# A change to a kernel

A Trainium2 kernel in raw Bass. Each change is traced through the code before it is run; then its result is given, and at the end why.

## The inputs

The reference program's inputs, by name, type and shape:

~~~text
x: float32 [8, 128, 128]
ctx_1024: float32 [8, 128, 128]
g_xattn: float32 [1]
g_ffn: float32 [1]
L0_xattn_Wq: float32 [128, 128]
L0_xattn_bq: float32 [128]
L0_xattn_Wk: float32 [128, 128]
L0_xattn_bk: float32 [128]
L0_xattn_Wv: float32 [128, 128]
L0_xattn_bv: float32 [128]
L0_xattn_Wo: float32 [128, 128]
L0_xattn_bo: float32 [128]
L0_ffn_gate_w: float32 [16, 128]
L0_ffn_gate_bias: float32 [16]
L0_ffn_w1: float32 [16, 96, 128]
L0_ffn_w2: float32 [16, 128, 96]
L0_ffn_w3: float32 [16, 96, 128]
L0_ffn_ws1: float32 [96, 128]
L0_ffn_ws2: float32 [128, 96]
L0_ffn_ws3: float32 [96, 128]
~~~

## The kernel

This version passes the check below. Parts that the changes do not touch are left out, as marked.

~~~python
from contextlib import ExitStack
import numpy as np
import concourse.bass as bass
from concourse import mybir
F32 = mybir.dt.float32
F32R = mybir.dt.float32r
BF16 = mybir.dt.bfloat16
ALU = mybir.AluOpType
ACT = mybir.ActivationFunctionType
AX_X = mybir.AxisListType.X
B, S, D = 8, 128, 128
H = 16
DK = D // H
NT = B * S
# ... lines 15 to 20 stand in the diff
TOP_G, TOP_E = 2, 4
SCALE = 2.5
EPS = 1e-5
PARTS = 3
SLOTS = {"q": (0, 0, 0, 1, 1, 2), "k": (0, 1, 2, 0, 1, 0)}
NS = len(SLOTS["q"])
KROWS = NS * DK
MROWS = KROWS + PARTS
NBLK = NE * NI // 128 + 1
SENT, MASKED, TAKEN = -3e38, -1e38, 3e38
def rows_of(k):
    return (NE * NI, NE * NI + NI) if k == 0 else ((k - 1) * 128, k * 128)
def flamingo(nc, x, k_pack, ctxT1, w_pack, vectors, w13T, w2T, out):
    with ExitStack() as stack:
        def sb(name, shape, dt=F32):
# ... lines 36 to 43 stand in the diff
        xb_sb = sb("xb_sb", [128, B, D])
        xn_sb = sb("xn_sb", [128, B, D])
# ... lines 46 to 52 stand in the diff
        gb_sb, gates = vec_sb[:, 2 * D:2 * D + NE], vec_sb[:, 2 * D + NE:2 * D + NE + 2]
        tg = sb("tg", [128, 2])
        w13_sb = sb("w13_sb", [128, 2, NE * NI + NI])
        w13hi = sb("w13hi", [128, 2, NE * NI + NI], F32R)
        w13lo = sb("w13lo", [128, 2, NE * NI + NI], F32R)
# ... lines 58 to 66 stand in the diff
        PT = sb("PT", [128, 2, H, S])
        negmax = sb("negmax", [128, 2, HP])
        maxrest = sb("maxrest", [128, 2, HP])
        maxpart = sb("maxpart", [128, 2, PARTS, HP], BF16)
        mT_sb = sb("mT_sb", [2 * PARTS * HP, 2, S], BF16)
        OA = sb("OA", [128, 4 * S])
        rden = sb("rden", [128, H])
        on_sb = sb("on_sb", [128, H, DK])
        onT = sb("onT", [128, S])
        stats = sb("stats", [128, B, 6])
        mv = sb("mv", [128, B, 2])
        lnv, rstd = sb("lnv", [128, B]), sb("rstd", [128, B])
        nt = sb("nt", [128, 3, B])
        x2T = sb("x2T", [128, HT])
        x2hi = [sb(f"x2hi{h}", [128, HT], F32R) for h in range(NHALF)]
        x2lo = [sb(f"x2lo{h}", [128, HT], F32R) for h in range(NHALF)]
        eneg = sb("eneg", [128, HB, NE])
        score = sb("score", [128, HB, NE])
# ... lines 85 to 90 left out
        masked = sb("masked", [128, HB, NE + TOP_E])
        top8 = sb("top8", [128, HB, 8])
        taken = sb("taken", [128, HB, NE + TOP_E])
        wsel = sb("wsel", [128, HB, NE])
        wsum = sb("wsum", [128, 3, HB])
        comb = sb("comb", [128, HB, NE])
        combrest = sb("combrest", [128, HB, NE])
        combpart = sb("combpart", [128, HB, PARTS, NE], BF16)
        combT = [sb(f"combT{h}", [PARTS * NE, HT], BF16) for h in range(NHALF)]
        sel = sb("sel", [PARTS * NE, NE, NI], BF16)
        hact = PT[:, 0, 0:12, :].rearrange("p (i c) q -> p i (c q)", i=3)
        silu = PT[:, 1, 0:8, :].rearrange("p (i c) q -> p i (c q)", i=2)
        su = PT[:, 1, 8:16, :].rearrange("p (i c) q -> p i (c q)", i=2)
# ... lines 104 to 111 stand in the diff
        ident_ready, bident_ready, consts = sem("ident_ready"), sem("bident_ready"), sem("consts")
        vpad_ready, kones = sem("vpad_ready"), sem("kones")
        xb_ready, sel_ready, wsplit = sem("xb_ready"), sem("sel_ready"), sem("wsplit")
        pool_step, dve_step = sem("pool_step"), sem("dve_step")
# ... lines 116 to 123 stand in the diff
        s1_done, max_read = sem("s1_done"), sem("max_read")
        parts_done, mt_done, mt_copied = sem("parts_done"), sem("mt_done"), sem("mt_copied")
        m_in = [sem("m_in0"), sem("m_in1")]
        s2_done, exp_done, pv_done, oa_ready = (sem("s2_done"), sem("exp_done"), sem("pv_done"),
                                                sem("oa_ready"))
        ot_done, on_ready, onT_done, onT_ready = (sem("ot_done"), sem("on_ready"), sem("onT_done"),
                                                  sem("onT_ready"))
        wo_done, x2_done = sem("wo_done"), sem("x2_done")
        x2T_ps, x2T_copied, x2hi_ready, x2lo_ready = (sem("x2T_ps"), sem("x2T_copied"),
                                                      sem("x2hi_ready"), sem("x2lo_ready"))
        logit_done, eneg_ready, comb_ready = sem("logit_done"), sem("eneg_ready"), sem("comb_ready")
        combT_ps, combT_ready = sem("combT_ps"), sem("combT_ready")
        g_done, u_done, c_done = sem("g_done"), sem("u_done"), sem("c_done")
        silu_done, u_read, h_done = sem("silu_done"), sem("u_read"), sem("h_done")
        hhi_done, hlo_done, hy_done = sem("hhi_done"), sem("hlo_done"), sem("hy_done")
# ... lines 139 to 150 stand in the diff
            return s - s // NBLK
        def wait_u_read(eng, s):
            if s >= 0 and s % NBLK:
# ... lines 154 to 185 stand in the diff
                for ph in range(2):
                    n = PARTS * HP
                    sp.dma_start(QS[h][64 * ph + KROWS:64 * ph + MROWS, :, ts],
                                 mT_sb[n * ph:n * ph + n, b % 2, :]).then_inc(m_in[b % 2], 16)
            for h in range(NHALF):
                sp.wait_ge(out_ready, h + 1)
                sp.dma_start(out[HB * h:HB * h + HB].rearrange("b s d -> s b d"),
                             o_sb[:, HB * h:HB * h + HB, :]).then_inc(out_sent, 16)
            sp.wait_ge(out_sent, 16 * NHALF)
        @block.gpsimd
        def _(pool):
            steps = [0]
            def step(ins):
                steps[0] += 1
                ins.then_inc(pool_step, 1)
                pool.wait_ge(pool_step, steps[0])
            step(pool.memset(identF[:, :], 0.0))
            pool.affine_select(out=identF[:, :], in_=identF[:, :], compare_op=ALU.not_equal, fill=1.0,
                               base=0, pattern=[[-1, 128]], channel_multiplier=1).then_inc(ident_ready, 1)
            pool.memset(KS[1][:, :, :].bitcast(F32), ONES2).then_inc(kones, 1)
            pool.wait_ge(ident_ready, 1)
            pool.tensor_copy(identB[:, :], identF[:, :]).then_inc(bident_ready, 1)
            step(pool.memset(v_pad[:, :, :, :], 0.0))
            pool.memset(v_pad[:, :, :, DK:DK + 1], 1.0).then_inc(vpad_ready, 1)
            pool.memset(masked[:, :, NE:NE + TOP_E], SENT).then_inc(consts, 1)
# ... lines 211 to 214 left out
            pool.wait_ge(vec_in, 16)
            pool.wait_ge(tanh_ready, 1)
            step(pool.tensor_scalar(bo_sb, bo_sb, tg[:, 0:1], None, ALU.mult))
            pool.wait_ge(x0_in, 16)
            pool.wait_ge(x1_in, 16)
            pool.tensor_tensor(xb_sb[:, :, :], x_sb[:, :, :],
# ... lines 221 to 227 stand in the diff
            step(pool.memset(sel[:, :, :], 0.0))
            for p in range(PARTS):
                ins = pool.affine_select(out=sel[:, :, :], in_=sel[:, :, :], compare_op=ALU.not_equal,
                                         fill=1.0, base=-NE * p, pattern=[[-1, NE], [0, NI]],
                                         channel_multiplier=1)
                if p < PARTS - 1:
                    step(ins)
                else:
                    ins.then_inc(sel_ready, 1)
            pool.wait_ge(w2_in, 32)
            pool.tensor_copy(w2hi[0:NI, 0, :], w2_sb[0:NI, 0, :])
            step(pool.tensor_copy(w2hi[:, 1:NBLK, :], w2_sb[:, 1:NBLK, :]))
            pool.tensor_tensor(w2lo[0:NI, 0, :], w2_sb[0:NI, 0, :], w2hi[0:NI, 0, :].bitcast(F32),
                               ALU.subtract)
            pool.tensor_tensor(w2lo[:, 1:NBLK, :], w2_sb[:, 1:NBLK, :],
                               w2hi[:, 1:NBLK, :].bitcast(F32), ALU.subtract).then_inc(wsplit, 1)
            def low_x2(h):
                pool.wait_ge(x2T_copied, h + 1)
                pool.wait_ge(x2hi_ready, h + 1)
                pool.tensor_tensor(x2lo[h][:, :], x2T[:, :], x2hi[h][:, :].bitcast(F32),
                                   ALU.subtract).then_inc(x2lo_ready, 1)
            low_x2(0)
            for s in range(2 * NBLK):
                r = rows_of(s % NBLK)
# ... lines 252 to 255 left out
                pool.tensor_tensor(hlo[0:n, s % 3, :], hact[0:n, s % 3, :],
                                   hhi[0:n, s % 3, :].bitcast(F32), ALU.subtract).then_inc(hlo_done, 1)
                if s == X2T_AT + 1:
                    low_x2(1)
        @block.scalar
        def _(act):
# ... lines 262 to 298 stand in the diff
            def move_maxima(b):
                act.wait_ge(mt_done, b + 1)
                if b >= 2:
                    act.wait_ge(m_in[b % 2], 32 * (b // 2))
                act.activation(mT_sb[:, b % 2, :], mT_ps, ACT.Copy).then_inc(mt_copied, 1)
            def exponentials(b, c):
                act.wait_ge(s2_done, 2 * b + c + 1)
                if b >= 2 and c == 0:
                    act.wait_ge(pv_done, b - 1)
                act.activation(PT[:, b % 2, :, :].rearrange("k (p h) q -> k p h q", p=2)
                               [:, :, 4 * c:4 * c + 4, :].rearrange("k p h q -> k p (h q)"),
                               ps[:, S2B:S2B + 2, :], ACT.Exp, scale=DK ** -0.5).then_inc(exp_done, 1)
            def move_values(b):
# ... lines 312 to 314 left out
                act.activation(OA[:, :], bank(OB), ACT.Copy).then_inc(oa_ready, 1)
            def move_onT(b):
                act.wait_ge(onT_done, b + 1)
                if b:
                    act.wait_ge(wo_done, b)
                act.activation(onT[:, :], bank(OB, S), ACT.Copy).then_inc(onT_ready, 1)
            def move_x2T(h):
                act.wait_ge(x2T_ps, h + 1)
                act.activation(x2hi[h][:, :], bank(MB), ACT.Copy).then_inc(x2hi_ready, 1)
# ... lines 324 to 326 left out
                act.activation(x2T[:, :], bank(MB), ACT.Copy).then_inc(x2T_copied, 1)
            def sigmoid_exp(h):
                act.wait_ge(logit_done, h + 1)
                act.activation(eneg[:, :, :], ps[:, MB, 0:HB * NE].rearrange("p (t e) -> p t e", e=NE),
                               ACT.Exp, scale=-1.0).then_inc(eneg_ready, 1)
            def move_combT(h):
                act.wait_ge(combT_ps, h + 1)
                act.activation(combT[h][:, :], combT_bank, ACT.Copy).then_inc(combT_ready, 1)
            for i in range(B + 3):
                if 1 <= i <= B:
# ... lines 337 to 354 stand in the diff
                n = r[1] - r[0]
                act.wait_ge(g_done, s + 1)
                wait_u_read(act, s - 2)
                act.activation(silu[0:n, s % 2, :], ps[0:n, GB + s % 2, :],
                               ACT.Silu).then_inc(silu_done, 1)
            def high_h(s):
                r = rows_of(s % NBLK)
# ... lines 362 to 365 left out
                act.activation(hhi[0:n, s % 3, :], hact[0:n, s % 3, :], ACT.Copy).then_inc(hhi_done, 1)
            def move_yT(h):
                act.wait_ge(hy_done, NBLK * (h + 1))
                if h:
                    act.wait_ge(y_ps, h)
                act.activation(yT[:, :], bank(YB), ACT.Copy).then_inc(yT_ready, 1)
            for s in range(2 * NBLK):
# ... lines 373 to 383 left out
                if s == NBLK + DOWN_LAG:
                    move_yT(0)
            high_h(2 * NBLK - 1)
            move_yT(1)
        @block.vector
        def _(dve):
            steps = [0]
            def step(ins):
                steps[0] += 1
                ins.then_inc(dve_step, 1)
                dve.wait_ge(dve_step, steps[0])
            dve.memset(KS[0][:, :, :].bitcast(F32), ONES2).then_inc(kones, 1)
            def ln_stats(src, b):
                return dve.bn_stats(stats[:, b, :], src[:, b, :])
            def ln_variance(cols):
                for b in range(cols.start, cols.stop):
# ... lines 400 to 439 stand in the diff
            def ln_all_stats(cols):
                for b in range(cols.start, cols.stop):
                    ins = ln_stats(x_sb, b)
# ... lines 443 to 467 stand in the diff
                if b:
                    dve.wait_ge(mt_done, b)
                step(dve.tensor_copy(maxpart[:, :, 0, :], negmax[:, :, :]))
                step(dve.tensor_tensor(maxrest[:, :, :], negmax[:, :, :], maxpart[:, :, 0, :],
                                       ALU.subtract))
                step(dve.tensor_copy(maxpart[:, :, 1, :], maxrest[:, :, :]))
                dve.tensor_tensor(maxpart[:, :, 2, :], maxrest[:, :, :], maxpart[:, :, 1, :],
                                  ALU.subtract).then_inc(parts_done, 1)
            def normalize(b):
                o = bank(TB).rearrange("q (h r) -> q h r", r=32)
# ... lines 478 to 480 left out
                step(dve.reciprocal(rden[:, :], o[:, :, DK]))
                if b:
                    dve.wait_ge(onT_done, b)
                dve.tensor_tensor(on_sb[:, :, :], o[:, :, 0:DK],
                                  rden[:, :].unsqueeze(2).broadcast_to([128, H, DK]),
                                  ALU.mult).then_inc(on_ready, 1)
            def residual(b):
# ... lines 488 to 494 stand in the diff
            def route_scores(h):
                dve.wait_ge(eneg_ready, h + 1)
                step(dve.tensor_scalar(eneg[:, :, :], eneg[:, :, :], 1.0, None, ALU.add))
                step(dve.reciprocal(score[:, :, :], eneg[:, :, :]))
                step(dve.tensor_tensor(biased[:, :, :], score[:, :, :],
                                       gb_sb.unsqueeze(1).broadcast_to([128, HB, NE]), ALU.add))
# ... lines 501 to 508 left out
                step(dve.tensor_tensor(gtop[:, 4, :], gtop[:, 0, :], gtop[:, 3, :], ALU.add))
            def route_groups():
                gs = gtop[:, 4, :].rearrange("p (t g) -> p t g", g=NG)
                other = gs.unsqueeze(2).broadcast_to([128, HB, NG, NG])
# ... lines 513 to 528 left out
            def route_top():
                for t in range(HB):
                    ins = dve.max(top8[:, t, :], masked[:, t, :])
                step(ins)
                step(dve.memset(top8[:, :, TOP_E:8], SENT))
                for t in range(HB):
                    ins = dve.match_replace(taken[:, t, :], top8[:, t, :], masked[:, t, :], TAKEN)
                step(ins)
            def route_weights(h):
                step(dve.scalar_tensor_tensor(wsel[:, :, :], taken[:, :, 0:NE], TAKEN / 2,
                                              score[:, :, :], ALU.is_ge, ALU.mult))
                step(dve.tensor_reduce(wsum[:, 0, :], wsel[:, :, :], AX_X, ALU.add))
                step(dve.tensor_scalar(wsum[:, 1, :], wsum[:, 0, :], 1e-20, None, ALU.add))
                step(dve.reciprocal(wsum[:, 2, :], wsum[:, 1, :]))
                step(dve.scalar_tensor_tensor(comb[:, :, :], wsel[:, :, :], SCALE,
                                              wsum[:, 2, :].unsqueeze(2).broadcast_to([128, HB, NE]),
# ... lines 545 to 547 left out
                step(dve.tensor_copy(combpart[:, :, 0, :], comb[:, :, :]))
                step(dve.tensor_tensor(combrest[:, :, :], comb[:, :, :], combpart[:, :, 0, :],
                                       ALU.subtract))
# ... lines 551 to 572 stand in the diff
                    route_groups()
                if i == HB + 5:
# ... lines 575 to 581 stand in the diff
                n = r[1] - r[0]
                dve.wait_ge(silu_done, s + 1)
                dve.wait_ge(u_done, s + 1)
# ... lines 585 to 587 left out
                if k == 0:
                    dve.tensor_tensor(hact[0:n, s % 3, :], silu[0:n, s % 2, :], ps[0:n, UB + s % 2, :],
                                      ALU.mult).then_inc(h_done, 1)
                else:
                    if s >= 2:
                        dve.wait_ge(h_done, s - 1)
                    dve.tensor_tensor(su[:, s % 2, :], silu[:, s % 2, :], ps[:, UB + s % 2, :],
# ... lines 595 to 597 left out
                    dve.tensor_tensor(hact[:, s % 3, :], su[:, s % 2, :], ps[:, CB + s % 2, :],
                                      ALU.mult).then_inc(h_done, 1)
            def finish(h):
                dve.wait_ge(y_ps, h + 1)
                dve.scalar_tensor_tensor(o_sb[:, HB * h:HB * h + HB, :].rearrange("p b d -> p (b d)"),
                                         bank(MB), tg[:, 1:2],
                                         x2_sb[:, HB * h:HB * h + HB, :].rearrange("p b d -> p (b d)"),
                                         ALU.mult, ALU.add).then_inc(out_ready, 1)
            for s in range(2 * NBLK):
# ... lines 607 to 615 left out
                if s == NBLK + DOWN_LAG + 1:
                    finish(0)
            finish(1)
        @block.tensor
        def _(pe):
# ... lines 621 to 673 stand in the diff
                    pe.wait_ge(exp_done, n)
                for i in range(4):
                    for ph in range(2):
                        hp = 4 * c + i
                        rows = slice(64 * ph, 64 * ph + MROWS)
                        ins = matmul(ps[:, S2B + ph, i * S:(i + 1) * S], KS[h][rows, hp, ts],
                                     QS[h][rows, hp, ts])
                ins.then_inc(s2_done, 1)
            def transpose_maxima(b):
# ... lines 683 to 689 stand in the diff
                    pe.wait_ge(on_ready, b - 2)
                pe.transpose(mT_ps, maxpart[:, :, :, :].rearrange("q p r h -> q (p r h)"),
                             identB[:, :]).then_inc(mt_done, 1)
            def values(b):
                pe.wait_ge(exp_done, 2 * b + 2)
# ... lines 695 to 701 stand in the diff
                        ins = matmul(ps[32 * j:32 * j + 32, OB, g * S:(g + 1) * S],
                                     v_pad[:, b, head, :], PT[:, b % 2, head, :])
                ins.then_inc(pv_done, 1)
            def transpose_values(b):
                pe.wait_ge(oa_ready, b + 1)
                pe.wait_ge(mt_copied, min(b + 3, B))
                if b:
                    pe.wait_ge(on_ready, b)
                for g in range(4):
                    ins = pe.transpose(ps[:, TB, g * S:(g + 1) * S], OA[:, g * S:(g + 1) * S],
                                       identF[:, :])
                ins.then_inc(ot_done, 1)
            def transpose_normalized(b):
                pe.wait_ge(on_ready, b + 1)
                pe.transpose(bank(OB, S), on_sb[:, :, :].rearrange("q h d -> q (h d)"),
# ... lines 717 to 725 stand in the diff
                for b in range(HB * h, HB * h + HB):
                    pe.wait_ge(xn_ready, B + b + 1)
                    ins = pe.transpose(ps[:, MB, (b % HB) * S:(b % HB + 1) * S], xn_sb[:, b, :],
                                       identF[:, :])
                ins.then_inc(x2T_ps, 1)
            def logits(h):
                pe.wait_ge(x2T_copied, h + 1)
                pe.wait_ge(x2hi_ready, h + 1)
                for t in range(HB):
                    ins = matmul(ps[:, MB, t * NE:(t + 1) * NE], x2T[:, t * S:(t + 1) * S], gw_sb)
                ins.then_inc(logit_done, 1)
            def transpose_comb(h):
                pe.wait_ge(comb_ready, h + 1)
                for t in range(HB):
# ... lines 740 to 768 stand in the diff
                return matmul(o, wlo, hi, start=False, stop=stop)
            def up(s):
                h, k = divmod(s, NBLK)
                r = rows_of(k)
                n = r[1] - r[0]
                cols = slice(*r)
# ... lines 775 to 780 left out
                split_product(ps[0:n, GB + s % 2, :], w13hi[:, 0, cols], w13lo[:, 0, cols],
                              x2hi[h][:, :], x2lo[h][:, :]).then_inc(g_done, 1)
                wait_u_read(pe, s - 2)
                split_product(ps[0:n, UB + s % 2, :], w13hi[:, 1, cols], w13lo[:, 1, cols],
# ... lines 785 to 796 left out
            def down(s):
# ... lines 798 to 806 left out
                split_product(bank(YB), w2hi[0:n, k, :], w2lo[0:n, k, :], hhi[0:n, s % 3, :],
                              hlo[0:n, s % 3, :], start=(k == 0), stop=(k == NBLK - 1)).then_inc(hy_done, 1)
            def transpose_y(h):
# ... lines 810 to 812 left out
                for t in range(HB):
                    ins = pe.transpose(ps[:, MB, t * D:(t + 1) * D], yT[:, t * S:(t + 1) * S],
                                       identF[:, :])
                ins.then_inc(y_ps, 1)
            for s in range(2 * NBLK + DOWN_LAG):
                if s < 2 * NBLK:
# ... lines 819 to 825 left out
                if s == COMBT_AT:
                    transpose_comb(1)
                if s == NBLK + DOWN_LAG + 1:
# ... lines 829 to 834 stand in the diff
           L0_xattn_Wv, L0_xattn_bv, L0_xattn_Wo, L0_xattn_bo, L0_ffn_gate_w, L0_ffn_gate_bias,
           L0_ffn_w1, L0_ffn_w2, L0_ffn_w3, L0_ffn_ws1, L0_ffn_ws2, L0_ffn_ws3):
    import concourse.bacc as bacc
    from concourse.bass_utils import run_bass_kernel_spmd
    def column(a):
        return np.asarray(a).reshape(D, 1)
    def side_by_side(*arrays):
        return np.ascontiguousarray(np.concatenate([np.asarray(a) for a in arrays], -1))
    def features_first(w, shared):
        return np.concatenate([np.asarray(w).reshape(NE * NI, D), np.asarray(shared)], 0).T
    ctxT = np.asarray(ctx_1024).reshape(NT, D).T
    w2 = np.transpose(np.asarray(L0_ffn_w2), (0, 2, 1)).reshape(NE * NI, D)
    w1, w3 = features_first(L0_ffn_w1, L0_ffn_ws1), features_first(L0_ffn_w3, L0_ffn_ws3)
# ... lines 848 to 855 stand in the diff
        "w13T": np.ascontiguousarray(np.stack([w1, w3], 1)),
        "w2T": np.ascontiguousarray(np.concatenate([w2, np.asarray(L0_ffn_ws2).T], 0)),
    }
    nc = bacc.Bacc("TRN2", target_bir_lowering=False, num_devices=1)
    args = [nc.dram_tensor(f"in_{n}", a.shape, mybir.dt.from_np(a.dtype), kind="ExternalInput").ap()
            for n, a in arrays.items()]
    out = nc.dram_tensor("out", (B, S, D), F32, kind="ExternalOutput").ap()
# ... lines 863 to 865 left out
~~~

## The check

Each version is built for the chip and then run in the instruction-level simulator with its race detector on. The run must end, and the outputs must be finite and agree with the reference within bounds. A version can fail by a data race, a semaphore race, a deadlock, NaN or inf, wrong values, a read of memory that it has not written, or a refusal by the build. The simulator fills memory that was never written with NaN and refuses most reads of bytes that still belong to an earlier tile.

## Change 1, to the kernel above

~~~diff
--- before.py
+++ after.py
@@ -15,6 +15,9 @@
 NHALF = 2
 HB = B // NHALF
 HT = NT // NHALF
+QT = NT // 4
+NQ = NT // QT
+QB = QT // S
 HP = H // 2
 NE, NI, NG = 16, 96, 4
 EG = NE // NG
@@ -36,8 +39,8 @@
             return stack.enter_context(nc.sbuf_tensor(name, shape, dt))
         def sem(name):
             return stack.enter_context(nc.semaphore(name))
-        k_sb = sb("k_sb", [128, D + 2 + HT])
-        ctx1_sb = sb("ctx1_sb", [128, HT])
+        k_sb = sb("k_sb", [128, D + 2 + QT])
+        ctx1_sb = sb("ctx1_sb", [128, NT - QT])
         w_sb = sb("w_sb", [128, 3 * D + NE])
         vec_sb = sb("vec_sb", [128, 2 * D + NE + 2])
         x_sb = sb("x_sb", [128, B, D])
@@ -46,7 +49,6 @@
         xnT = sb("xnT", [128, NT])
         x2_sb = sb("x2_sb", [128, B, D])
         wk_sb, bk_sb, bq_sb = k_sb[:, 0:D], k_sb[:, D:D + 1], k_sb[:, D + 1:D + 2]
-        ctx_sb = [k_sb[:, D + 2:D + 2 + HT], ctx1_sb[:, :]]
         wq_sb, wv_sb, wo_sb = w_sb[:, 0:D], w_sb[:, D:2 * D], w_sb[:, 2 * D:3 * D]
         gw_sb = w_sb[:, 3 * D:3 * D + NE]
         bv_sb, bo_sb = vec_sb[:, 0:D], vec_sb[:, D:2 * D]
@@ -58,9 +60,8 @@
         w2_sb = sb("w2_sb", [128, NBLK, D])
         w2hi, w2lo = sb("w2hi", [128, NBLK, D], F32R), sb("w2lo", [128, NBLK, D], F32R)
         identF, identB = sb("identF", [128, 128]), sb("identB", [128, 128], BF16)
-        full = sb("full", [128, HT])
-        rest = sb("rest", [128, HT])
-        part = {"q": sb("qpart", [128, NS, HT], BF16), "k": sb("kpart", [128, NS, HT], BF16)}
+        rest = sb("rest", [128, 2, QT])
+        part = {"q": sb("qpart", [128, 2, NS, QT], BF16), "k": sb("kpart", [128, 2, NS, QT], BF16)}
         QS = [sb(f"QS{h}", [128, HP, HT], BF16) for h in range(NHALF)]
         KS = [sb(f"KS{h}", [128, HP, HT], BF16) for h in range(NHALF)]
         v_pad = sb("v_pad", [128, B, H, 32])
@@ -104,8 +105,8 @@
         hhi, hlo = sb("hhi", [128, 3, HT], F32R), sb("hlo", [128, 3, HT], F32R)
         yT = sb("yT", [128, HT])
         o_sb = xb_sb
-        scr = {t: [nc.dram_tensor(f"scr_{t}{h}", [H * DK, NS * HT], BF16, kind="Internal").ap()
-                   for h in range(NHALF)] for t in "qk"}
+        scr = {t: [nc.dram_tensor(f"scr_{t}{c}", [H * DK, NS * QT], BF16, kind="Internal").ap()
+                   for c in range(NQ)] for t in "qk"}
         ps = stack.enter_context(nc.psum_tensor("ps", [128, 8, 512], F32))
         x0_in, x1_in, kp_in, ctx1_in = sem("x0_in"), sem("x1_in"), sem("kp_in"), sem("ctx1_in")
         w_in, vec_in, w13_in, w2_in = sem("w_in"), sem("vec_in"), sem("w13_in"), sem("w2_in")
@@ -116,8 +117,8 @@
         tanh_ready = sem("tanh_ready")
         kproj, qproj, vproj = sem("kproj"), sem("qproj"), sem("vproj")
         proj_moved, slots_ready = sem("proj_moved"), sem("slots_ready")
-        scr_out = {t: [sem(f"scr_out_{t}{h}") for h in range(NHALF)] for t in "qk"}
-        stacked = {t: [sem(f"stacked_{t}{h}") for h in range(NHALF)] for t in "qk"}
+        scr_out = {t: [sem(f"scr_out_{t}{c}") for c in range(NQ)] for t in "qk"}
+        stacked = {t: [sem(f"stacked_{t}{c}") for c in range(NQ)] for t in "qk"}
         var_ready, rstd_guess = sem("var_ready"), sem("rstd_guess")
         xn_ready, xnT_ps, xnT_ready = sem("xn_ready"), sem("xnT_ps"), sem("xnT_ready")
         v_ready = sem("v_ready")
@@ -139,12 +140,16 @@
         yT_ready, y_ps, out_ready, out_sent = (sem("yT_ready"), sem("y_ps"), sem("out_ready"),
                                                sem("out_sent"))
         block = stack.enter_context(nc.Block())
-        S1B, S2B, OB, TB, YB, MB = 0, 2, 4, 5, 6, 7
+        S1B, S2B, OB, TB, YB, MB = (0, 6), 2, 4, 5, 6, 7
         GB, UB, CB = 0, 2, 4
         mT_ps = ps[0:2 * PARTS * HP, TB, 0:S // 2].bitcast(BF16)
         combT_bank = ps[0:PARTS * NE, MB, 0:HT // 2].bitcast(BF16)
         def bank(n, cols=512):
             return ps[:, n, 0:cols]
+        def ctxT(first, n):
+            if first < QT:
+                return k_sb[:, D + 2 + first:D + 2 + first + n]
+            return ctx1_sb[:, first - QT:first - QT + n]
         def tok(b):
             return b // HB, slice((b % HB) * S, (b % HB + 1) * S)
         def routed(s):
@@ -154,32 +159,44 @@
                 eng.wait_ge(u_read, routed(s))
             elif s >= 0:
                 eng.wait_ge(h_done, s + 1)
-        PROJ = [("k", 0), ("q", 0), ("k", 1), ("q", 1)]
+        PROJ = [(t, c) for c in range(NQ) for t in "kq"]
+        PROJ_BANK = {("k", 0): 0, ("q", 0): 1, ("k", 1): 4, ("q", 1): 5, ("k", 2): 3, ("q", 2): 4}
+        def proj_ps(t, c):
+            cols = slice(QT * (c == 3), QT * (c == 3) + QT)
+            return ps[:, PROJ_BANK[t, min(c, 2)], cols]
+        def gather(eng, n):
+            t, c = PROJ[n]
+            dst = QS if t == "q" else KS
+            cols = slice(QT * (c % 2), QT * (c % 2) + QT)
+            eng.wait_ge(scr_out[t][c], 16)
+            if t == "k":
+                eng.wait_ge(kones, 2)
+            for ph in range(2):
+                src = scr[t][c][HP * DK * ph:HP * DK * (ph + 1), :]
+                eng.dma_start(dst[c // 2][64 * ph:64 * ph + KROWS, :, cols],
+                              src.rearrange("(h d) (s t) -> (d s) h t", d=DK, s=NS)
+                              ).then_inc(stacked[t][c], 16)
         @block.sync
         def _(sp):
-            sp.dma_start(x_sb[:, 0:HB, :], x[0:HB].rearrange("b s d -> s b d")).then_inc(x0_in, 16)
+            sp.dma_start(x_sb[:, 0:QB, :], x[0:QB].rearrange("b s d -> s b d")).then_inc(x0_in, 16)
             sp.dma_start(k_sb[:, :], k_pack).then_inc(kp_in, 16)
-            sp.dma_start(x_sb[:, HB:B, :], x[HB:B].rearrange("b s d -> s b d")).then_inc(x1_in, 16)
+            sp.dma_start(x_sb[:, QB:B, :], x[QB:B].rearrange("b s d -> s b d")).then_inc(x1_in, 16)
             sp.dma_start(ctx1_sb[:, :], ctxT1).then_inc(ctx1_in, 16)
             def spread(n):
-                t, h = PROJ[n]
+                t, c = PROJ[n]
                 sp.wait_ge(slots_ready, n + 1)
-                sp.dma_start(scr[t][h], part[t][:, :, :].rearrange("p s t -> p (s t)"))\
-                    .then_inc(scr_out[t][h], 16)
-            def gather(n):
-                t, h = PROJ[n]
-                dst = QS if t == "q" else KS
-                sp.wait_ge(scr_out[t][h], 16)
-                if t == "k":
-                    sp.wait_ge(kones, 2)
-                for ph in range(2):
-                    src = scr[t][h][HP * DK * ph:HP * DK * (ph + 1), :]
-                    sp.dma_start(dst[h][64 * ph:64 * ph + KROWS, :, :],
-                                 src.rearrange("(h d) (s t) -> (d s) h t", d=DK, s=NS)
-                                 ).then_inc(stacked[t][h], 16)
-            for n in range(len(PROJ)):
+                sp.dma_start(scr[t][c], part[t][:, c % 2, :, :].rearrange("p s t -> p (s t)"))\
+                    .then_inc(scr_out[t][c], 16)
+            spread(0)
+            spread(1)
+            gather(sp, 0)
+            spread(2)
+            gather(sp, 1)
+            spread(3)
+            gather(sp, 2)
+            gather(sp, 3)
+            for n in range(4, len(PROJ)):
                 spread(n)
-                gather(n)
             for b in range(B):
                 h, ts = tok(b)
                 sp.wait_ge(mt_copied, b + 1)
@@ -221,7 +238,7 @@
                                bo_sb.unsqueeze(1).broadcast_to([128, B, D]),
                                ALU.add).then_inc(xb_ready, 1)
             for i in range(2):
-                pool.wait_ge(w13_in, 16)
+                pool.wait_ge(w13_in, 16 * (i + 1))
                 step(pool.tensor_copy(w13hi[:, i, :], w13_sb[:, i, :]))
                 pool.tensor_tensor(w13lo[:, i, :], w13_sb[:, i, :], w13hi[:, i, :].bitcast(F32),
                                    ALU.subtract).then_inc(wsplit, 1)
@@ -262,37 +279,39 @@
             act.dma_start(w_sb[:, :], w_pack).then_inc(w_in, 16)
             act.dma_start(vec_sb[:, :], vectors.partition_broadcast(128)).then_inc(vec_in, 16)
             act.preload_act_table_set("natural_log_exp_and_others")
-            def move_projection(n, bias, proj_done, count, bank_no):
-                t, h = PROJ[n]
-                act.wait_ge(proj_done, count)
-                if n:
-                    act.wait_ge(slots_ready, n)
-                act.activation(full[:, :], bank(bank_no), ACT.Identity, bias=bias)
-                if n >= 2:
-                    act.wait_ge(scr_out[t][0], 16)
-                act.activation(part[t][:, 0, :], bank(bank_no), ACT.Identity,
-                               bias=bias).then_inc(proj_moved, 1)
+            def first_part(n):
+                t, c = PROJ[n]
+                act.wait_ge(kproj if t == "k" else qproj, min(c, 2) + 1)
+                if c >= 2:
+                    act.wait_ge(scr_out[t][c - 2], 16)
+                if c == 3:
+                    act.wait_ge(slots_ready, n - 1)
+                act.activation(part[t][:, c % 2, 0, :], proj_ps(t, c), ACT.Identity,
+                               bias=bk_sb if t == "k" else bq_sb).then_inc(proj_moved, 1)
             def guess_rstd(n, cols):
                 act.wait_ge(var_ready, n + 1)
                 act.activation(lnv[:, cols], nt[:, 0, cols], ACT.Ln).then_inc(rstd_guess, 1)
                 act.wait_ge(rstd_guess, 2 * n + 1)
                 act.activation(rstd[:, cols], lnv[:, cols], ACT.Exp, scale=-0.5).then_inc(rstd_guess, 1)
-            def move_xnT(h):
-                act.wait_ge(xnT_ps, h + 1)
-                act.activation(xnT[:, HT * h:HT * h + HT], bank(2 + h), ACT.Copy).then_inc(xnT_ready, 1)
-            guess_rstd(0, slice(0, HB))
+            def move_xnT(n):
+                cols = XN_COLS[n]
+                act.wait_ge(xnT_ps, n + 1)
+                act.activation(xnT[:, cols], bank(2 + n % 2, cols.stop - cols.start),
+                               ACT.Copy).then_inc(xnT_ready, 1)
+            guess_rstd(0, slice(0, QB))
+            act.dma_start(w13_sb[:, 0, :], w13T[:, 0, :]).then_inc(w13_in, 16)
             act.wait_ge(kp_in, 16)
-            move_projection(0, bk_sb, kproj, 1, 0)
             move_xnT(0)
-            guess_rstd(1, slice(HB, B))
-            move_projection(1, bq_sb, qproj, 1, 4)
+            first_part(0)
+            guess_rstd(1, slice(QB, B))
+            first_part(1)
+            first_part(2)
             move_xnT(1)
-            move_projection(2, bk_sb, kproj, 2, 1)
-            move_projection(3, bq_sb, qproj, 2, 5)
-            act.dma_start(w13_sb[:, :, :], w13T).then_inc(w13_in, 16)
-            act.dma_start(w2_sb[:, 1:NBLK, :],
-                          w2T[0:NE * NI, :].rearrange("(k p) n -> p k n", p=128)).then_inc(w2_in, 16)
-            act.dma_start(w2_sb[0:NI, 0, :], w2T[NE * NI:NE * NI + NI, :]).then_inc(w2_in, 16)
+            first_part(3)
+            move_xnT(2)
+            for n in range(4, len(PROJ)):
+                first_part(n)
+            act.dma_start(w13_sb[:, 1, :], w13T[:, 1, :]).then_inc(w13_in, 16)
             act.wait_ge(vec_in, 16)
             act.activation(tg[:, :], gates, ACT.Tanh).then_inc(tanh_ready, 1)
             act.preload_act_table_set("natural_log_exp_and_others")
@@ -337,18 +356,24 @@
                     move_maxima(i - 1)
                 if i == HB + 3:
                     guess_rstd(2, slice(0, HB))
+                if 2 <= i < B + 2:
+                    exponentials(i - 2, 0)
                 if i >= 3:
                     move_values(i - 3)
                 if i == HB + 4:
                     move_x2T(0)
                 if 2 <= i < B + 2:
-                    exponentials(i - 2, 0)
+                    exponentials(i - 2, 1)
                 if i >= 3:
                     move_onT(i - 3)
-                if 2 <= i < B + 2:
-                    exponentials(i - 2, 1)
                 if i == HB + 4:
                     sigmoid_exp(0)
+                if i == 2:
+                    for n in range(4, len(PROJ)):
+                        gather(act, n)
+                    act.dma_start(w2_sb[:, 1:NBLK, :], w2T[0:NE * NI, :]
+                                  .rearrange("(k p) n -> p k n", p=128)).then_inc(w2_in, 16)
+                    act.dma_start(w2_sb[0:NI, 0, :], w2T[NE * NI:NE * NI + NI, :]).then_inc(w2_in, 16)
             guess_rstd(3, slice(HB, B))
             def silus(s):
                 r = rows_of(s % NBLK)
@@ -400,40 +425,41 @@
                     ins = dve.bn_aggr(mv[:, b, :], stats[:, b, :])
                 step(ins)
                 dve.tensor_scalar(nt[:, 0, cols], mv[:, cols, 1], EPS, None, ALU.add).then_inc(var_ready, 1)
-            def ln_apply(n, src, cols):
+            def ln_refine(n, cols):
                 dve.wait_ge(rstd_guess, 2 * n + 2)
                 step(dve.tensor_tensor(nt[:, 1, cols], rstd[:, cols], rstd[:, cols], ALU.mult))
                 step(dve.scalar_tensor_tensor(nt[:, 2, cols], nt[:, 1, cols], -0.5, nt[:, 0, cols],
                                               ALU.mult, ALU.mult))
                 step(dve.scalar_tensor_tensor(nt[:, 1, cols], nt[:, 2, cols], 1.5, rstd[:, cols],
                                               ALU.add, ALU.mult))
+            def ln_apply(src, cols):
                 for b in range(cols.start, cols.stop):
                     dve.tensor_scalar(xn_sb[:, b, :], src[:, b, :], mv[:, b, 0:1], nt[:, 1, b:b + 1],
                                       ALU.subtract, ALU.mult).then_inc(xn_ready, 1)
             def split(n):
-                t, h = PROJ[n]
-                p = part[t]
+                t, c = PROJ[n]
+                p, left = part[t][:, c % 2, :, :], rest[:, n % 2, :]
                 dve.wait_ge(proj_moved, n + 1)
-                if n:
-                    dve.wait_ge(slots_ready, n)
+                if n >= 2:
+                    dve.wait_ge(slots_ready, n - 1)
+                step(dve.scalar_tensor_tensor(left, proj_ps(t, c), bk_sb if t == "k" else bq_sb,
+                                              p[:, 0, :], ALU.add, ALU.subtract))
                 if t == "q":
-                    step(dve.tensor_tensor(rest[:, :], full[:, :], p[:, 0, :], ALU.subtract))
-                    dve.tensor_copy(p[:, 1:3, :], p[:, 0:1, :].broadcast_to([128, 2, HT]))
-                    step(dve.tensor_copy(p[:, 3, :], rest[:, :]))
+                    step(dve.tensor_copy(p[:, 3, :], left))
+                    dve.tensor_copy(p[:, 1:3, :], p[:, 0:1, :].broadcast_to([128, 2, QT]))
                     dve.tensor_copy(p[:, 4, :], p[:, 3, :])
-                    last = dve.tensor_tensor(p[:, 5, :], rest[:, :], p[:, 3, :], ALU.subtract)
+                    last = dve.tensor_tensor(p[:, 5, :], left, p[:, 3, :], ALU.subtract)
                 else:
-                    step(dve.tensor_tensor(rest[:, :], full[:, :], p[:, 0, :], ALU.subtract))
-                    step(dve.tensor_copy(p[:, 1, :], rest[:, :]))
+                    step(dve.tensor_copy(p[:, 1, :], left))
                     dve.tensor_copy(p[:, 3:5, :], p[:, 0:2, :])
                     dve.tensor_copy(p[:, 5, :], p[:, 0, :])
-                    last = dve.tensor_tensor(p[:, 2, :], rest[:, :], p[:, 1, :], ALU.subtract)
+                    last = dve.tensor_tensor(p[:, 2, :], left, p[:, 1, :], ALU.subtract)
                 last.then_inc(slots_ready, 1)
             def move_v(n):
                 dve.wait_ge(vproj, n + 1)
                 dve.tensor_tensor(
                     v_pad[:, HB * n:HB * n + HB, :, 0:DK],
-                    bank(6 + n).rearrange("p (b h d) -> p b h d", b=HB, d=DK),
+                    bank(OB).rearrange("p (b h d) -> p b h d", b=HB, d=DK),
                     bv_sb.rearrange("p (h d) -> p h d", d=DK).unsqueeze(1)
                     .broadcast_to([128, HB, H, DK]), ALU.add).then_inc(v_ready, 1)
             lo4, hi4 = slice(0, HB), slice(HB, B)
@@ -443,25 +469,26 @@
                 step(ins)
                 ln_variance(cols)
             dve.wait_ge(x0_in, 16)
-            ln_all_stats(lo4)
+            ln_all_stats(slice(0, QB))
+            ln_refine(0, slice(0, QB))
+            ln_apply(x_sb, slice(0, QB))
             dve.wait_ge(x1_in, 16)
-            ln_all_stats(hi4)
-            ln_apply(0, x_sb, lo4)
+            ln_all_stats(slice(QB, B))
+            dve.wait_ge(kp_in, 16)
             split(0)
-            ln_apply(1, x_sb, hi4)
+            ln_refine(1, slice(QB, B))
+            ln_apply(x_sb, slice(QB, 2 * QB))
             split(1)
             split(2)
-            dve.wait_ge(vec_in, 16)
-            dve.wait_ge(vpad_ready, 1)
-            move_v(0)
-            split(3)
-            move_v(1)
+            ln_apply(x_sb, slice(2 * QB, B))
+            for n in range(3, len(PROJ)):
+                split(n)
             def maxima(b, c):
                 dve.wait_ge(s1_done, 2 * b + c + 1)
                 if b and c == 0:
                     dve.wait_ge(parts_done, b)
                 dve.tensor_reduce(negmax[:, :, 4 * c:4 * c + 4],
-                                  ps[:, S1B:S1B + 2, :].rearrange("q p (h k) -> q p h k", k=S),
+                                  ps[:, S1B[c]:S1B[c] + 2, :].rearrange("q p (h k) -> q p h k", k=S),
                                   AX_X, ALU.max, negate=True).then_inc(max_read, 1)
             def maxima_parts(b):
                 dve.wait_ge(max_read, 2 * b + 2)
@@ -488,7 +515,7 @@
                 dve.wait_ge(wo_done, b + 1)
                 if b == 0:
                     dve.wait_ge(xb_ready, 1)
-                dve.scalar_tensor_tensor(x2_sb[:, b, :], bank(YB, D), tg[:, 0:1], xb_sb[:, b, :],
+                dve.scalar_tensor_tensor(x2_sb[:, b, :], ps[:, OB, S:S + D], tg[:, 0:1], xb_sb[:, b, :],
                                          ALU.mult, ALU.add).then_inc(x2_done, 1)
                 dve.wait_ge(x2_done, b + 1)
                 step(ln_stats(x2_sb, b))
@@ -551,22 +578,28 @@
                 step(dve.tensor_copy(combpart[:, :, 1, :], combrest[:, :, :]))
                 dve.tensor_tensor(combpart[:, :, 2, :], combrest[:, :, :], combpart[:, :, 1, :],
                                   ALU.subtract).then_inc(comb_ready, 1)
-            for i in range(B + 3):
+            for i in range(B + 4):
                 if i < B:
                     maxima(i, 0)
+                if i == 0:
+                    dve.wait_ge(vec_in, 16)
+                    dve.wait_ge(vpad_ready, 1)
+                if i < 2:
+                    move_v(i)
+                if i >= 4:
+                    residual(i - 4)
+                if i == HB + 3:
+                    ln_variance(lo4)
                 if i < B:
                     maxima(i, 1)
-                if i >= 3:
+                if i == HB + 3:
+                    ln_refine(2, lo4)
+                    dve.wait_ge(xnT_ps, len(XN_COLS))
+                    ln_apply(x2_sb, lo4)
+                if 3 <= i < B + 3:
                     normalize(i - 3)
                 if i < B:
                     maxima_parts(i)
-                if i >= 3:
-                    residual(i - 3)
-                if i == HB + 2:
-                    ln_variance(lo4)
-                if i == HB + 3:
-                    dve.wait_ge(xnT_ps, NHALF)
-                    ln_apply(2, x2_sb, lo4)
                 if i == HB + 4:
                     dve.wait_ge(consts, 2)
                     route_scores(0)
@@ -575,7 +608,8 @@
                     route_top()
                     route_weights(0)
             ln_variance(hi4)
-            ln_apply(3, x2_sb, hi4)
+            ln_refine(3, hi4)
+            ln_apply(x2_sb, hi4)
             def ffn_step(s):
                 k = s % NBLK
                 r = rows_of(k)
@@ -621,53 +655,67 @@
             def matmul(o, lhsT, rhs, start=True, stop=True):
                 return pe.matmul(o, lhsT, rhs, start=start, stop=stop)
             def project_v(n):
+                if n:
+                    pe.wait_ge(v_ready, n)
+                else:
+                    pe.wait_ge(slots_ready, len(PROJ))
                 for b in range(HB * n, HB * n + HB):
-                    ins = matmul(ps[:, 6 + n, (b % HB) * D:(b % HB + 1) * D],
-                                 ctx_sb[n][:, (b % HB) * S:(b % HB + 1) * S], wv_sb)
+                    ins = matmul(ps[:, OB, (b % HB) * D:(b % HB + 1) * D], ctxT(b * S, S), wv_sb)
                 ins.then_inc(vproj, 1)
-            def transpose_xn(h):
-                for b in range(HB * h, HB * h + HB):
+            def transpose_xn(n):
+                cols = XN_COLS[n]
+                if n == 2:
+                    pe.wait_ge(xnT_ready, 1)
+                for b in range(cols.start // S, cols.stop // S):
                     pe.wait_ge(xn_ready, b + 1)
-                    ins = pe.transpose(ps[:, 2 + h, (b % HB) * S:(b % HB + 1) * S], xn_sb[:, b, :],
-                                       identF[:, :])
+                    at = b * S - cols.start
+                    ins = pe.transpose(ps[:, 2 + n % 2, at:at + S], xn_sb[:, b, :], identF[:, :])
                 ins.then_inc(xnT_ps, 1)
-            def project_q(h):
-                pe.wait_ge(xnT_ready, h + 1)
-                matmul(bank(4 + h), wq_sb, xnT[:, HT * h:HT * h + HT]).then_inc(qproj, 1)
+            def project_k(n):
+                cols = XN_COLS[n]
+                if n == 1:
+                    pe.wait_ge(ctx1_in, 16)
+                if n == 2:
+                    pe.wait_ge(xnT_ready, 2)
+                matmul(bank(PROJ_BANK["k", n], cols.stop - cols.start), wk_sb,
+                       ctxT(cols.start, cols.stop - cols.start)).then_inc(kproj, 1)
+            def project_q(n):
+                cols = XN_COLS[n]
+                pe.wait_ge(xnT_ready, n + 1)
+                if n == 2:
+                    pe.wait_ge(slots_ready, 3)
+                matmul(bank(PROJ_BANK["q", n], cols.stop - cols.start), wq_sb,
+                       xnT[:, cols]).then_inc(qproj, 1)
             pe.wait_ge(kp_in, 16)
-            matmul(bank(0), wk_sb, ctx_sb[0]).then_inc(kproj, 1)
+            project_k(0)
             pe.wait_ge(ident_ready, 1)
             pe.wait_ge(w_in, 16)
             transpose_xn(0)
             project_q(0)
-            pe.wait_ge(ctx1_in, 16)
-            matmul(bank(1), wk_sb, ctx_sb[1]).then_inc(kproj, 1)
+            project_k(1)
             transpose_xn(1)
             project_q(1)
-            project_v(0)
-            project_v(1)
+            transpose_xn(2)
+            project_k(2)
+            project_q(2)
             def scores(b, c):
                 n = 2 * b + c
                 h, ts = tok(b)
-                if n == 0:
-                    pe.wait_ge(proj_moved, 3)
-                if n == 0 or n == 2 * HB:
-                    pe.wait_ge(stacked["k"][h], 32)
-                    pe.wait_ge(stacked["q"][h], 32)
-                if n:
-                    pe.wait_ge(max_read, n)
+                if c == 0 and b % QB == 0:
+                    pe.wait_ge(stacked["k"][b // QB], 32)
+                    pe.wait_ge(stacked["q"][b // QB], 32)
+                if n >= 2:
+                    pe.wait_ge(max_read, n - 1)
                 for i in range(4):
                     for ph in range(2):
                         hp = 4 * c + i
                         rows = slice(64 * ph, 64 * ph + KROWS)
-                        ins = matmul(ps[:, S1B + ph, i * S:(i + 1) * S], QS[h][rows, hp, ts],
+                        ins = matmul(ps[:, S1B[c] + ph, i * S:(i + 1) * S], QS[h][rows, hp, ts],
                                      KS[h][rows, hp, ts])
                 ins.then_inc(s1_done, 1)
             def scores_less_max(b, c):
                 n = 2 * b + c
                 h, ts = tok(b)
-                if n == 0:
-                    pe.wait_ge(xnT_ready, 2)
                 if c == 0:
                     pe.wait_ge(m_in[b % 2], 32 * (b // 2 + 1))
                 if n:
@@ -683,7 +731,6 @@
                 pe.wait_ge(parts_done, b + 1)
                 if b == 0:
                     pe.wait_ge(bident_ready, 1)
-                    pe.wait_ge(proj_moved, 4)
                 else:
                     pe.wait_ge(mt_copied, b)
                 if b >= 3:
@@ -695,7 +742,7 @@
                 if b == 0:
                     pe.wait_ge(v_ready, 2)
                 else:
-                    pe.wait_ge(onT_ready, b)
+                    pe.wait_ge(x2_done, b)
                 for g in range(4):
                     for j in range(4):
                         head = 4 * g + j
@@ -717,9 +764,7 @@
                              identF[:, :]).then_inc(onT_done, 1)
             def project_out(b):
                 pe.wait_ge(onT_ready, b + 1)
-                if b:
-                    pe.wait_ge(x2_done, b)
-                matmul(bank(YB, D), onT[:, :], wo_sb).then_inc(wo_done, 1)
+                matmul(ps[:, OB, S:S + D], onT[:, :], wo_sb).then_inc(wo_done, 1)
             def transpose_x2(h):
                 if h:
                     pe.wait_ge(combT_ready, h)
@@ -740,29 +785,31 @@
                     ins = pe.transpose(combT_bank[:, t * S:(t + 1) * S],
                                        combpart[:, t, :, :].rearrange("p r e -> p (r e)"), identB[:, :])
                 ins.then_inc(combT_ps, 1)
-            for i in range(B + 3):
+            for i in range(B + 4):
                 if i < B:
                     scores(i, 0)
+                if i < 2:
+                    project_v(i)
+                if i >= 4:
+                    project_out(i - 4)
                 if 1 <= i <= B:
                     transpose_maxima(i - 1)
-                if i >= 3:
+                if 2 <= i < B + 2:
+                    scores_less_max(i - 2, 0)
+                if 3 <= i < B + 3:
                     values(i - 3)
                 if i < B:
                     scores(i, 1)
                 if i == HB + 4:
                     transpose_x2(0)
-                if i >= 3:
+                if 3 <= i < B + 3:
                     transpose_values(i - 3)
                 if 2 <= i < B + 2:
-                    scores_less_max(i - 2, 0)
-                if i >= 3:
+                    scores_less_max(i - 2, 1)
+                if 3 <= i < B + 3:
                     transpose_normalized(i - 3)
                 if i == HB + 4:
                     logits(0)
-                if 2 <= i < B + 2:
-                    scores_less_max(i - 2, 1)
-                if i >= 3:
-                    project_out(i - 3)
             def split_product(o, whi, wlo, hi, lo, start=True, stop=True):
                 matmul(o, whi, hi, start=start, stop=False)
                 matmul(o, whi, lo, start=False, stop=False)
@@ -829,6 +876,7 @@
                     transpose_y(0)
             transpose_y(1)
 ONES2 = float(np.array([0x3F803F80], np.uint32).view(np.float32)[0])
+XN_COLS = (slice(0, QT), slice(QT, 2 * QT), slice(2 * QT, NT))
 DOWN_LAG = 3
 X2T_AT, LOGITS_AT, COMBT_AT = 0, 2, 7
 def kernel(x, ctx_1024, g_xattn, g_ffn, L0_xattn_Wq, L0_xattn_bq, L0_xattn_Wk, L0_xattn_bk,
@@ -848,8 +896,8 @@
     arrays = {
         "x": np.ascontiguousarray(x),
         "k_pack": side_by_side(np.asarray(L0_xattn_Wk).T, column(L0_xattn_bk), column(L0_xattn_bq),
-                               ctxT[:, 0:HT]),
-        "ctxT1": side_by_side(ctxT[:, HT:NT]),
+                               ctxT[:, 0:QT]),
+        "ctxT1": side_by_side(ctxT[:, QT:NT]),
         "w_pack": side_by_side(np.asarray(L0_xattn_Wq).T, np.asarray(L0_xattn_Wv).T,
                                np.asarray(L0_xattn_Wo).T, np.asarray(L0_ffn_gate_w).T),
         "vectors": side_by_side(L0_xattn_bv, L0_xattn_bo, L0_ffn_gate_bias, g_xattn, g_ffn),
~~~

### Trace

1. Hunks in diff order.
- Constants: QT=256, NQ=4, QB=2.
- Buffers: `k_sb` loses 256 columns, `ctx1_sb` gains 256, `full` goes, and `rest` and `part` become two-slot.
- `scr`, `scr_out`, `stacked`: four chunks per tensor.
- S1B becomes (0, 6); `ctxT`, `PROJ_BANK`, `proj_ps` and `gather` are new.
- SP: x split 2/6 batches, with spreads and gathers 0 to 3.
- Pool: `w13_in` wait becomes `16 * (i + 1)`.
- ACT: `first_part`, three `move_xnT`, `w13_sb` loaded by two DMAs, gathers 4 to 7 and w2 at i == 2.
- DVE: `split` from PSUM, `ln_refine`, `move_v` from OB, residual one trip later from OB columns S:S+D.
- PE: projections in three pieces, alternating score banks, loop to B+4.
- Host: context split at QT.

2. Space and shapes. `full` frees 2048 bytes. `rest` is 2·256·4 = 2048 as before, `part` is 2·6·256·2 = 6144 as before, and the two context buffers cancel. The total falls. `ctxT(512, 512)` gives `ctx1_sb` columns 256:768, the end of a 768-column buffer, so indexing holds.

3. Projection banks. k0 is in 0, q0 in 1, k1 in 4, q1 in 5, k2/k3 in 3, q2/q3 in 4. Is a bank overwritten early? `project_k(2)` writes bank 3 after `xnT_ready` 2, and bank 3 last held xnT piece 1. `project_q(2)` writes bank 4 after `slots_ready` 3, so split(2), the last reader of k1, is finished. `transpose_xn(2)` reuses bank 2 after `xnT_ready` 1. No early write appears.

4. The PSUM page makes ACT and DVE reads of one bank collide. first_part(6) reads bank 3 columns 256:512, while split(4) reads columns 0:256. `act.wait_ge(slots_ready, n - 1)` with n=6 asks for 5, so splits 0 to 4 are done. For n=7 it asks for 6, so split(5) on bank 4 is done. Other n have their own bank between `first_part` and `split`, tied by `proj_moved`.

5. Part slots. first_part(4) writes `part["k"]` slot 0 after `scr_out["k"][0]` reaches 16; that DMA has a semaphore of its own. DVE writes the other entries only after `proj_moved`, which follows that wait. `left` alternates, and split(n) waits for `slots_ready` n-1, so split(n-2) is done. In q, entries 0 to 2 get part 0, 3 and 4 part 1, 5 part 2; in k, 0,1,2,0,1,0. Both match SLOTS. The `scalar_tensor_tensor` has one PSUM tensor input and an SBUF scalar, legal for VectorE, and `kp_in` is waited before split(0).

6. Start-up order, as a possible cycle. DVE: stats of two batches, refine(0), apply, stats of six, split(0), refine(1), apply, split(1), split(2), apply, split(3) onward. ACT: guess 0, xnT 0, part 0, guess 1, parts 1 and 2, xnT 1, part 3, xnT 2. split(0) needs part 0, already ahead of guess 1. guess 1 needs `var_ready` 2, issued before split(0). part 3 needs project_q(1), which needs xnT 1. xnT 2 needs the apply after split(2), which needs part 2. Every edge points backward, so there is no cycle here.

7. The w13 load. ACT issues, after guess 0:
`act.dma_start(w13_sb[:, 0, :], w13T[:, 0, :]).then_inc(w13_in, 16)`
and after the last `first_part`:
`act.dma_start(w13_sb[:, 1, :], w13T[:, 1, :]).then_inc(w13_in, 16)`.
Pool runs `pool.wait_ge(w13_in, 16 * (i + 1))`: 16 for i=0, 32 for i=1. Can the 16 come from anything but the first DMA? Between the two issues ACT waits on `kp_in`, `xnT_ps`, `kproj`, `qproj`, `slots_ready`, `scr_out`, `var_ready`, `rstd_guess`. None depends on `w13_in`. Nothing therefore orders completion of the first DMA before issue of the second.

8. Could sharing ACT's queue order them? The Trainium skill's DMA page says completion is not FIFO per issuing engine, and that two DMAs in flight on one semaphore can fill each other's count. With 10 engines done from DMA 0 and 6 from DMA 1, the value is 16 while `w13_sb[:, 0, :]` is partly unwritten. `pool.tensor_copy(w13hi[:, 0, :], w13_sb[:, 0, :])` then reads it. Before, one DMA fed this semaphore. The i=0 wait can be met by different increments; the suspicion stands. The wait for 32 is sound, being the full total.

9. Other shared counts. `stacked[t][c]` takes two DMAs and is waited only at 32. `w2_in` likewise. `m_in` is waited in whole rounds of 32. `x0_in` and `x1_in` are separate. Only `w13_in` is waited part-way with both increments outstanding.

10. Gathers on ACT at i=2. scores(4, 0) needs chunk 2, and gathers 4 and 5 are issued at ACT trip 2 once SP spreads them; SP issues spreads 4 to 7 before its maxima loop. Destination columns QT·(c%2) and rows up to KROWS do not meet the maxima rows. No cycle results.

11. Loop, middle trip i=7. PE: scores(7,0) needs `max_read` 13, then project_out(3), transpose_maxima(6), less_max(5,0), and values(4) needing `x2_done` 4. DVE does maxima(7,0), then residual(3), which supplies it, then maxima(7,1). Bank OB: project_out(3) follows `onT_ready` 4 and values(4) follows residual(3)'s read. ACT gives guess 2 after `var_ready` 3, and DVE refines after maxima(7,1). It advances.

12. Last trips. project_out(7) and residual(7) run at i=11; guess 3 follows the ACT loop, and `ln_variance(hi4)` feeds it. transpose_x2(0) at i=8 writes bank 7 after `xn_ready` from the apply at DVE trip 7, which follows maxima(7,1)'s read of that bank. Removed waits: `xnT_ready` 2 and `proj_moved` 4 are covered by `parts_done`, since DVE passes all splits first. `project_v(0)` has `slots_ready` 8 before it writes bank 4. Some feed-forward waits are left out and are not guessed at.

13. Weighing. Banks, slots and loop order close on printed waits. The one open place is `w13_in`: two unordered DMAs on one semaphore with a wait at half the total. The unsafe read of `w13_sb` is its consequence, and the ambiguous wait is met first. The forecast is a semaphore race; the residual doubt is whether the detector treats one queue's DMAs as ordered.

Verdict before the run: it fails with a semaphore race (chance of passing: 14 in 100).

### Result

The version failed with a semaphore race.

~~~text
SemaphoreRace: Pool (I-140) waits for semaphore $106 w13_in >= 16, which can be met by Activation (I-256) (incremented it to 16) and also by Activation (I-290) (incremented it to 32): on hardware the wait may pass after either.
~~~

## Trying a fix

Steps 7 and 8 found this fault: `w13_in >= 16`, Pool's I-140, is the i=0 wait, and Activation's I-256 and I-290 are the two `w13_sb` DMAs. A repair can give each DMA its own count while keeping the early load.

~~~diff
--- before.py
+++ after.py
@@ -111,4 +111,5 @@
         x0_in, x1_in, kp_in, ctx1_in = sem("x0_in"), sem("x1_in"), sem("kp_in"), sem("ctx1_in")
         w_in, vec_in, w13_in, w2_in = sem("w_in"), sem("vec_in"), sem("w13_in"), sem("w2_in")
+        w13b_in = sem("w13b_in")
         ident_ready, bident_ready, consts = sem("ident_ready"), sem("bident_ready"), sem("consts")
         vpad_ready, kones = sem("vpad_ready"), sem("kones")
@@ -239,5 +240,5 @@
                                ALU.add).then_inc(xb_ready, 1)
             for i in range(2):
-                pool.wait_ge(w13_in, 16 * (i + 1))
+                pool.wait_ge((w13_in, w13b_in)[i], 16)
                 step(pool.tensor_copy(w13hi[:, i, :], w13_sb[:, i, :]))
                 pool.tensor_tensor(w13lo[:, i, :], w13_sb[:, i, :], w13hi[:, i, :].bitcast(F32),
@@ -312,5 +313,5 @@
             for n in range(4, len(PROJ)):
                 first_part(n)
-            act.dma_start(w13_sb[:, 1, :], w13T[:, 1, :]).then_inc(w13_in, 16)
+            act.dma_start(w13_sb[:, 1, :], w13T[:, 1, :]).then_inc(w13b_in, 16)
             act.wait_ge(vec_in, 16)
             act.activation(tg[:, :], gates, ACT.Tanh).then_inc(tanh_ready, 1)
~~~

Each half of `w13_sb` now has one DMA, one semaphore and one wait for its full 16, so neither wait can be met by the other transfer. The order of issue is unchanged, and no cycle is added. One more semaphore is used, which likely fits. The remaining risk is a second fault hidden by the first, in the reused banks or in left-out waits; steps 3 to 5 and 10 to 12 found none, so a pass is likely. Chance of passing: 83 in 100.

The patched version passed the check.

The passing run confirms that a semaphore for each transfer clears the race and that no further fault of the kind checked shows in this version; it was not run on a chip. The patch cures the fault: each wait now asks for the full count of the one DMA that it guards. It gives up one more semaphore and keeps the early load and both transfers in flight. The printed lines show no other place to mend.

## Why change 1 failed

The deciding rule is from the DMA page of the Trainium skill: a DMA's count is made of engine completions, and one issuing engine's DMAs do not complete in FIFO order, so while two DMAs on one semaphore may be in flight together, a wait below their combined total does not show that either has landed. Before the change a single `w13_sb` transfer fed it, and both Pool trips waited for its whole 16. A chip could therefore read partly stale `w13_sb[:, 0, :]` (not run).

The trace in hindsight. The forecast before the run was right, and steps 7 and 8 decided it. The recount agrees: 10 + 6 engine completions make 16, first_part(6) waits for 5 and first_part(7) for 6, and scores(7,0) waits for `max_read` 13. The residual doubt of step 13, whether the detector orders one queue's DMAs, is settled by the message for these two DMAs' increments of `w13_in`: it does not. Step 12 leaves some feed-forward waits to unprinted lines. The patched version keeps the banks, slots and loop order of steps 3 to 6 and 10 to 12, and passed.

To carry over. When one DMA is split into two that keep a shared semaphore, check every wait below the combined total: unless the second issue is ordered after the first's completion or after the wait itself, 16 of 32 does not prove that either transfer has landed.
